# A change to a kernel

A Trainium2 kernel in Tile for eight cores. Each change is traced through the code before it is run; then its result is given, and at the end why.

## The inputs

From the reference program:

~~~python
kernel_name = 'mk_xattn_ffn_d2_seqx_r4_316195'
~~~

The reference program's inputs, by name, type and shape, before any split over the cores:

~~~text
x: bfloat16 [16, 112, 256]
ctx_1024: bfloat16 [16, 375, 256]
L0_xattn_Wq: bfloat16 [256, 256]
L0_xattn_bq: bfloat16 [256]
L0_xattn_Wk: bfloat16 [256, 256]
L0_xattn_bk: bfloat16 [256]
L0_xattn_Wv: bfloat16 [256, 256]
L0_xattn_bv: bfloat16 [256]
L0_xattn_Wo: bfloat16 [256, 256]
L0_xattn_bo: bfloat16 [256]
L0_ffn_classifier_weight: bfloat16 [40, 256]
L0_ffn_e_score_correction_bias: bfloat16 [40]
L0_ffn_gate_up_proj: bfloat16 [40, 256, 256]
L0_ffn_down_proj: bfloat16 [32, 256, 128]
L1_xattn_Wq: bfloat16 [256, 256]
L1_xattn_bq: bfloat16 [256]
L1_xattn_Wk: bfloat16 [256, 256]
L1_xattn_bk: bfloat16 [256]
L1_xattn_Wv: bfloat16 [256, 256]
L1_xattn_bv: bfloat16 [256]
L1_xattn_Wp: bfloat16 [256, 256]
L1_xattn_bp: bfloat16 [256]
L1_ffn_w_gate: bfloat16 [704, 256]
L1_ffn_w_up: bfloat16 [704, 256]
L1_ffn_w_down: bfloat16 [256, 704]
~~~

## The kernel

This version passes the check below.

~~~python
from concourse import bass, mybir
AF = mybir.ActivationFunctionType
OP = mybir.AluOpType
AX = mybir.AxisListType
BF = mybir.dt.bfloat16
F16 = mybir.dt.float16
F32 = mybir.dt.float32
F32R = mybir.dt.float32r
I32 = mybir.dt.int32
NT = 112
H = 256
NC = 384
NE = 32
FF = 704
MAGIC = 4194304.0
TIE = 1.0 + 2.0 ** -21
SHIFT = (2.0, 16.0)
def input_shard_spec():
    s = ("core_a", "core_b", "hbm")
    return {"x": (s, None, None), "ctx_1024": (s, None, None)}
def kernel(tc, ins, outs):
    nc = tc.nc
    V, S, G, T = nc.vector, nc.scalar, nc.gpsimd, nc.tensor
    out = outs[0]
    with (
        tc.sbuf_pool(name="cst", bufs=1) as cst,
        tc.sbuf_pool(name="wk", bufs=2) as wk,
        tc.sbuf_pool(name="wk3", bufs=2) as wk3,
        tc.tile_pool(name="ps_s", bufs=6, space=bass.MemoryType.PSUM) as ps_s,
        tc.tile_pool(name="ps_o", bufs=2, space=bass.MemoryType.PSUM) as ps_o,
    ):
        def ps(pool, dt=F32):
            n = 512 if dt in (F32, F32R) else 1024
            return pool.tile([128, n], dt, tag="t", name="ps")
        x_in = []
        for b in range(2):
            t = cst.tile([NT, H], BF, name=f"xin{b}")
            nc.scalar.dma_start(out=t[:], in_=ins["x"][b])
            x_in.append(t)
        ctxT = cst.tile([128, 2, 2, NC], BF, name="ctxT")
        def ld_ctx(b):
            c = ins["ctx_1024"][b]
            nc.sync.dma_start_transpose(out=ctxT[:, :, b, 0:368], in_=c[0:368, :])
            nc.sync.dma_start_transpose(out=ctxT[:, :, b, 368:384], in_=c[359:375, :])
        wqT, wkT, woT = {}, {}, {}
        wvT = cst.tile([128, 2, 512], BF, name="wvT")
        def ld_w(dst, name):
            nc.sync.dma_start_transpose(out=dst, in_=ins[name][:, :])
        for L in range(2):
            wqT[L] = cst.tile([128, 2, H], BF, name=f"wqT{L}")
            wkT[L] = cst.tile([128, 2, H], BF, name=f"wkT{L}")
            woT[L] = cst.tile([128, 2, H], BF, name=f"woT{L}")
        p0, p1 = "L0_xattn_", "L1_xattn_"
        wnat = {}
        for n in (p0 + "Wk", p0 + "Wq", p0 + "Wv", p1 + "Wv", p0 + "Wo"):
            t = cst.tile([128, 2, H], BF, name="n_" + n)
            nc.scalar.dma_start(out=t[:], in_=ins[n].rearrange("(a p) h -> p a h", p=128))
            wnat[n] = t
        ld_ctx(0)
        ld_ctx(1)
        wcn = cst.tile([40, H], BF, name="wcn")
        nc.scalar.dma_start(out=wcn[:], in_=ins["L0_ffn_classifier_weight"][:, :])
        wcT = cst.tile([128, 2, 40], BF, name="wcT")
        gu = ins["L0_ffn_gate_up_proj"].rearrange("e i h -> (e i) h")
        dn = ins["L0_ffn_down_proj"].rearrange("e h i -> (e h) i")
        wgu, wdn = [], []
        for g in range(8):
            t = cst.tile([128, 2, 1024], BF, name=f"wgu{g}")
            nc.sync.dma_start_transpose(out=t[:], in_=gu[g * 1024:(g + 1) * 1024, :])
            wgu.append(t)
            t = cst.tile([128, 1, 1024], BF, name=f"wdn{g}")
            nc.sync.dma_start_transpose(out=t[:], in_=dn[g * 1024:(g + 1) * 1024, :])
            wdn.append(t)
            if g == 1:
                ld_w(wkT[1][:], p1 + "Wk")
                ld_w(wqT[1][:], p1 + "Wq")
                ld_w(woT[1][:], p1 + "Wp")
        brow = cst.tile([128, 7, H], BF, name="brow")
        G.memset(brow[:], 0.0)
        for i, n in enumerate((p0 + "bq", p0 + "bv", p1 + "bv", p0 + "bo", p1 + "bq", p1 + "bp")):
            G.dma_start(out=brow[0:1, i, :], in_=ins[n].rearrange("(o h) -> o h", o=1))
        BQ, BV, BO = (0, 4), 1, (3, 5)
        ebias = cst.tile([NT, 40], BF, name="ebias")
        G.dma_start(
            out=ebias[:],
            in_=ins["L0_ffn_e_score_correction_bias"].rearrange("(o h) -> o h", o=1).broadcast_to([NT, 40]),
        )
        fw_g = cst.tile([128, 6, H], BF, name="fw_g")
        fw_u = cst.tile([128, 6, H], BF, name="fw_u")
        fw_d = cst.tile([128, 2, 768], BF, name="fw_d")
        G.memset(fw_d[:, :, FF:768], 0.0)
        for t, n in ((fw_g, "L1_ffn_w_gate"), (fw_u, "L1_ffn_w_up")):
            G.memset(t[:, 5, :], 0.0)
            w = ins[n]
            G.dma_start(out=t[:, 0:5, :], in_=w[0:640, :].rearrange("(a p) h -> p a h", p=128))
            G.dma_start(out=t[0:64, 5, :], in_=w[640:704, :])
        G.dma_start(out=fw_d[:, :, 0:FF], in_=ins["L1_ffn_w_down"].rearrange("(a p) h -> p a h", p=128))
        onesf = cst.tile([128, 128], F32, name="onesf")
        G.memset(onesf[:], 1.0)
        identf = cst.tile([128, 128], F32, name="identf")
        G.affine_select(out=identf[:], in_=onesf[:], compare_op=OP.is_equal, fill=0.0, base=0,
                        pattern=[[-1, 128]], channel_multiplier=1)
        ident = cst.tile([128, 128], F16, name="ident")
        V.tensor_copy(out=ident[:], in_=identf[:])
        identb = cst.tile([128, 128], BF, name="identb")
        V.tensor_copy(out=identb[:], in_=identf[:])
        ones = cst.tile([128, 128], BF, name="ones")
        V.memset(ones[:], 1.0)
        mhalf = cst.tile([128, 1], F32, name="mhalf")
        V.memset(mhalf[:], -0.5)
        ma = cst.tile([128, 1], F32, name="ma")
        mb = cst.tile([128, 1], F32, name="mb")
        cmask = cst.tile([128, 1], F32, name="cmask")
        G.affine_select(out=ma[:], in_=onesf[:, 0:1], compare_op=OP.is_ge, fill=0.0, base=111,
                        pattern=[[0, 1]], channel_multiplier=-1)
        G.affine_select(out=mb[:], in_=onesf[:, 0:1], compare_op=OP.is_ge, fill=0.0, base=-121,
                        pattern=[[0, 1]], channel_multiplier=1)
        V.tensor_tensor(out=cmask[:], in0=ma[:], in1=mb[:], op=OP.add)
        pidx = cst.tile([128, 1], I32, name="pidx")
        G.iota(pidx[:], pattern=[[0, 1]], base=0, channel_multiplier=1)
        pand = cst.tile([128, 1], I32, name="pand")
        V.tensor_single_scalar(out=pand[:], in_=pidx[:], scalar=16, op=OP.bitwise_and)
        pf = cst.tile([128, 1], F32, name="pf")
        V.tensor_copy(out=pf[:], in_=pand[:])
        qmask = cst.tile([128, 2, 2], F32, name="qmask")
        for L, sc in ((0, 0.25), (1, -0.25)):
            V.tensor_scalar(out=qmask[:, L, 1:2], in0=pf[:], scalar1=sc / 16.0, scalar2=None, op0=OP.mult)
            V.tensor_scalar(out=qmask[:, L, 0:1], in0=pf[:], scalar1=-sc / 16.0, scalar2=sc, op0=OP.mult, op1=OP.add)
        selc = cst.tile([128, 32], F32, name="selc")
        G.tensor_tensor(out=selc[:], in0=identf[:, 0:32], in1=identf[:, 32:64], op=OP.add)
        sel = cst.tile([128, 32], F16, name="sel")
        G.tensor_copy(out=sel[:], in_=selc[:])
        kT = {}
        vt = {}
        e_t = {}
        for L in range(2):
            for b in range(2):
                kT[L, b] = cst.tile([128, 2, NC], F32R if L == 0 else F16, name=f"kT{L}{b}")
                v = cst.tile([128, 3, 16, 17], F16, name=f"v{L}{b}")
                V.memset(v[:, 0:2, :, 16:17], 1.0)
                V.tensor_copy(out=v[:, 2, :, 16], in_=cmask[:].broadcast_to([128, 16]))
                vt[L, b] = v
        for b in range(2):
            t = cst.tile([128, 2, 12 * 224 + 16], BF, name=f"e{b}")
            G.memset(t[:, :, 12 * 224:], 0.0)
            e_t[b] = t
        whl = [cst.tile([NT, 128], F16, name=f"whl{b}") for b in range(2)]
        for b in range(2):
            V.memset(whl[b][:, 64:128], 0.0)
        def layernorm(x, b, hl):
            st = wk.tile([NT, 6], F32, name="st")
            mv = wk.tile([NT, 2], F32, name="mv")
            rs = wk.tile([NT, 2], F32, name="rs")
            V.bn_stats(out=st[:], in_=x[:])
            V.bn_aggr(out=mv[:], in_=st[:])
            V.tensor_scalar(out=rs[:, 0:1], in0=mv[:, 1:2], scalar1=1e-5, scalar2=None, op0=OP.add)
            G.tensor_tensor(out=rs[:, 1:2], in0=rs[:, 0:1], in1=mhalf[:NT, :], op=OP.pow)
            xn = wk.tile([NT, H], F32, name="xn")
            xh = wk.tile([NT, 2, H], F16, name="xh")
            def norm(o):
                V.tensor_scalar(out=o, in0=x[:], scalar1=mv[:, 0:1], scalar2=rs[:, 1:2],
                                op0=OP.subtract, op1=OP.mult)
            if hl:
                norm(xh[:, 0, :])
            norm(xn[:])
            if hl:
                V.tensor_tensor(out=xh[:, 1, :], in0=xn[:], in1=xh[:, 0, :], op=OP.subtract)
            return xn, xh
        def transposed(src, dt=F16, nb=4, dst=None, cols=NT):
            p = ps(ps_s, dt)
            for i in range(nb):
                T.transpose(p[:, i * NT:(i + 1) * NT], src[:, i * 128:(i + 1) * 128],
                            (ident if dt == F16 else identb)[:NT, :NT])
            V.tensor_copy(out=dst[:, 0:nb * NT], in_=p[:, 0:nb * NT])
        def pe_w(name, dst, eng):
            p = ps(ps_s, BF)
            pv = p[:, 0:512].rearrange("p (k r) -> p k r", k=2)
            for k in range(2):
                for a in range(2):
                    T.transpose(pv[:, k, a * 128:(a + 1) * 128], wnat[name][:, a, k * 128:(k + 1) * 128], identb[:])
            eng(out=dst, in_=pv)
        def pe_wc():
            p = ps(ps_s, BF)
            for k in range(2):
                T.transpose(p[:, k * 40:(k + 1) * 40], wcn[:, k * 128:(k + 1) * 128], identb[:40, :40])
            V.tensor_copy(out=wcT[:].rearrange("p k e -> p (k e)"), in_=p[:, 0:80])
        def kv_proj(L, b):
            for m in range(2):
                p = ps(ps_s)
                for k in range(2):
                    T.matmul(p[:, :NC], wkT[L][:, k, m * 128:(m + 1) * 128], ctxT[:, k, b, :],
                             start=k == 0, stop=k == 1)
                S.copy(out=kT[L, b][:, m, :], in_=p[:, :NC])
                yield
        def v_proj(b):
            for blk in range(3):
                p = ps(ps_s)
                for k in range(2):
                    T.matmul(p[:], ctxT[:, k, b, blk * 128:(blk + 1) * 128], wvT[:, k, :],
                             start=k == 0, stop=False)
                T.matmul(p[:], ones[:], brow[:, BV:BV + 2, :].rearrange("p a h -> p (a h)"), start=False, stop=True)
                for L in range(2):
                    src = p[:, L * 256:(L + 1) * 256].rearrange("p (h d) -> p h d", d=16)
                    if blk == 2:
                        S.activation(out=vt[L, b][:, blk, :, 0:16], in_=src, func=AF.Copy, scale=cmask[:])
                    else:
                        V.tensor_copy(out=vt[L, b][:, blk, :, 0:16], in_=src)
                yield
        def attention(L, b, x, x_new):
            xn, xh = layernorm(x, b, True)
            xT = wk.tile([128, 4 * NT], F16, name="xT")
            transposed(xh[:].rearrange("p a h -> p (a h)"), dst=xT)
            qp = wk.tile([128, 2, 2, NT], F32R if L == 0 else F16, name=f"qp{L}")
            pq = ps(ps_s)
            for m in range(2):
                o = pq[:, m * NT:(m + 1) * NT]
                for i in range(4):
                    T.matmul(o, wqT[L][:, i % 2, m * 128:(m + 1) * 128], xT[:, i * NT:(i + 1) * NT],
                             start=i == 0, stop=False)
                T.matmul(o, brow[:, BQ[L], m * 128:(m + 1) * 128], ones[:, :NT], start=False, stop=True)
            for m in range(2):
                V.tensor_tensor(out=qp[:, m], in0=pq[:, m * NT:(m + 1) * NT].unsqueeze(1).broadcast_to([128, 2, NT]),
                                in1=qmask[:, L, :].unsqueeze(2).broadcast_to([128, 2, NT]), op=OP.mult)
            yield
            e = e_t[b][:].bitcast(F16) if L == 0 else e_t[b][:]
            ev = [e[:, m, 0:12 * 224].rearrange("p (j k c) -> p j k c", j=4, k=3) for m in range(2)]
            po = ps(ps_o)
            for m in range(2):
                for ks in ((0, 1), (2,)):
                    sp = [ps(ps_s) for _ in range(4)]
                    for i, k in enumerate(ks):
                        for j in range(4):
                            T.matmul(sp[j][:, i * 224:(i + 1) * 224],
                                     kT[L, b][32 * j:32 * j + 32, m, k * 128:(k + 1) * 128],
                                     qp[32 * j:32 * j + 32, m].rearrange("p a c -> p (a c)"),
                                     start=True, stop=True, tile_position=(32 * j, 0))
                    for j in range(4):
                        n = len(ks)
                        S.activation(out=ev[m][:, j, ks[0]:ks[0] + n, :],
                                     in_=sp[j][:, 0:n * 224].rearrange("p (k c) -> p k c", c=224),
                                     func=AF.Exp, bias=-SHIFT[L])
                    yield
                for h in range(8):
                    j, par = h // 2, h % 2
                    hd = m * 8 + h
                    for k in range(3):
                        off = (j * 3 + k) * 224 + par * NT
                        T.matmul(po[:, hd * 17:(hd + 1) * 17], e[:, m, off:off + 128], vt[L, b][:, k, hd, :],
                                 start=k == 0, stop=k == 2)
                yield
            pov = po[:NT, 0:272].rearrange("p (h d) -> p h d", d=17)
            rz = wk.tile([NT, 16], F32, name="rz")
            V.reciprocal(out=rz[:], in_=pov[:, :, 16])
            on = wk.tile([NT, H], F32, name="on")
            oh = wk.tile([NT, 2, H], F16, name="oh")
            V.tensor_tensor(out=on[:].rearrange("p (h d) -> p h d", d=16), in0=pov[:, :, 0:16],
                            in1=rz[:].unsqueeze(2).broadcast_to([NT, 16, 16]), op=OP.mult)
            S.copy(out=oh[:, 0, :], in_=on[:])
            V.tensor_tensor(out=oh[:, 1, :], in0=on[:], in1=oh[:, 0, :], op=OP.subtract)
            oT = wk.tile([128, 4 * NT], F16, name="oT")
            transposed(oh[:].rearrange("p a h -> p (a h)"), dst=oT)
            pw = ps(ps_s)
            for i in range(4):
                T.matmul(pw[:NT, :H], oT[:, i * NT:(i + 1) * NT], woT[L][:, i % 2, :], start=i == 0, stop=False)
            T.matmul(pw[:NT, :H], ones[:, :NT], brow[:, BO[L], :], start=False, stop=True)
            V.tensor_tensor(out=x_new[:], in0=pw[:NT, :H], in1=x[:], op=OP.add)
            yield
        def moe(b, x, x_new):
            xn, xh = layernorm(x, b, True)
            xT = wk.tile([128, 4 * NT], F16, name="mxT")
            transposed(xh[:].rearrange("p a h -> p (a h)"), dst=xT)
            pl = ps(ps_s)
            for i in range(4):
                T.matmul(pl[:NT, :40], xT[:, i * NT:(i + 1) * NT], wcT[:, i % 2, :], start=i == 0, stop=i == 3)
            lg = wk.tile([NT, 40], F32, name="lg")
            V.tensor_copy(out=lg[:], in_=pl[:NT, 0:40])
            sm = wk.tile([NT, 8], F32, name="sm")
            V.tensor_reduce(out=sm[:, 0:1], in_=lg[:], axis=AX.X, op=OP.max, negate=True)
            ex = wk.tile([NT, 40], F32, name="ex")
            S.activation(out=ex[:], in_=lg[:], func=AF.Exp, bias=sm[:, 0:1], accum_out=sm[:, 1:2])
            V.reciprocal(out=sm[:, 2:3], in_=sm[:, 1:2])
            bs = wk.tile([NT, 40], F32, name="bs")
            V.scalar_tensor_tensor(out=bs[:], in0=ex[:], scalar=sm[:, 2:3], in1=ebias[:], op0=OP.mult, op1=OP.add)
            m8 = wk.tile([NT, 8], F32, name="m8")
            V.max(out=m8[:], in_=bs[:])
            V.memset(m8[:, 6:8], -3e38)
            mr = wk.tile([NT, 40], F32, name="mr")
            V.match_replace(out=mr[:], in_to_replace=m8[:], in_values=bs[:], imm_value=-1e30)
            V.tensor_tensor(out=mr[:], in0=mr[:], in1=bs[:], op=OP.is_lt)
            V.tensor_scalar(out=ex[:], in0=ex[:], scalar1=sm[:, 2:3], scalar2=2.5, op0=OP.mult, op1=OP.mult)
            w = wk.tile([NT, 40], F32, name="w")
            V.tensor_tensor(out=w[:], in0=ex[:], in1=mr[:], op=OP.mult)
            V.tensor_copy(out=whl[b][:, 0:32], in_=w[:, 0:32])
            V.tensor_tensor(out=whl[b][:, 32:64], in0=w[:, 0:32], in1=whl[b][:, 0:32], op=OP.subtract)
            V.tensor_reduce(out=sm[:, 3:4], in_=w[:, 32:40], axis=AX.X, op=OP.add)
            pt = ps(ps_s, F16)
            T.transpose(pt[:, :NT], whl[b][:], ident[:NT, :NT])
            wT = wk.tile([128, NT], F16, name="wT")
            V.tensor_copy(out=wT[:], in_=pt[:, :NT])
            base = wk.tile([NT, H], F32, name="base")
            V.scalar_tensor_tensor(out=base[:], in0=xn[:], scalar=sm[:, 3:4], in1=x[:], op0=OP.mult, op1=OP.add)
            yield
            acc = ps(ps_o)
            pend = None
            def down(g, hh, hl):
                for e in range(4):
                    for i, t in enumerate((hh, hl)):
                        T.matmul(acc[:NT, :H], t[:, e * NT:(e + 1) * NT], wdn[g][:, 0, e * 256:(e + 1) * 256],
                                 start=g == 0 and e == 0 and i == 0, stop=g == 7 and e == 3 and i == 1)
            for g in range(8):
                pg, pu, pw = ps(ps_s), ps(ps_s), ps(ps_s)
                for u, p in ((0, pg), (1, pu)):
                    for e in range(4):
                        c = e * 256 + u * 128
                        for i in range(4):
                            T.matmul(p[:, e * NT:(e + 1) * NT], wgu[g][:, i % 2, c:c + 128],
                                     xT[:, i * NT:(i + 1) * NT], start=i == 0, stop=i == 3)
                for e in range(4):
                    T.matmul(pw[:, e * NT:(e + 1) * NT], sel[:, g * 4 + e:g * 4 + e + 1].broadcast_to([128, 128]), wT[:], start=True, stop=True)
                n = 4 * NT
                wb = wk3.tile([128, n], F32, name="wb")
                S.copy(out=wb[:], in_=pw[:, :n])
                sg = wk3.tile([128, n], F32, name="sg")
                S.activation(out=sg[:], in_=pg[:, :n], func=AF.Tanh, scale=0.5)
                t1 = wk3.tile([128, n], F32, name="t1")
                V.scalar_tensor_tensor(out=t1[:], in0=sg[:], scalar=1.0, in1=pu[:, :n], op0=OP.add, op1=OP.mult)
                G.tensor_tensor(out=wb[:], in0=t1[:], in1=wb[:], op=OP.mult)
                h = wk3.tile([128, n], F32, name="h")
                V.scalar_tensor_tensor(out=h[:], in0=wb[:], scalar=0.5, in1=pg[:, :n], op0=OP.mult, op1=OP.mult)
                hh = wk3.tile([128, n], F16, name="hh")
                S.copy(out=hh[:], in_=h[:])
                hl = wk3.tile([128, n], F16, name="hl")
                V.tensor_tensor(out=hl[:], in0=h[:], in1=hh[:], op=OP.subtract)
                if pend:
                    down(*pend)
                pend = (g, hh, hl)
                yield
            down(*pend)
            V.tensor_tensor(out=x_new[:], in0=acc[:NT, :H], in1=base[:], op=OP.add)
            yield
        def fq(src, dst, P, nb, pool, M):
            n = nb * 16
            def b3(t):
                return t.rearrange("p (a c) -> p a c", c=16)
            am = pool.tile([P, nb], F32, name="fq_am")
            V.tensor_reduce(out=am[:], in_=b3(src), axis=AX.X, op=OP.max, apply_absolute_value=True)
            sc = pool.tile([P, nb], F32, name="fq_sc")
            V.tensor_scalar(out=sc[:], in0=am[:], scalar1=TIE / 6.0, scalar2=1e-12, op0=OP.mult, op1=OP.max)
            iv = pool.tile([P, nb], F32, name="fq_iv")
            V.reciprocal(out=iv[:], in_=sc[:])
            y = pool.tile([P, n], F32, name="fq_y")
            M.tensor_tensor(out=b3(y[:]), in0=b3(src), in1=iv[:].unsqueeze(2).broadcast_to([P, nb, 16]), op=OP.mult)
            u = pool.tile([P, n], F32, name="fq_u")
            S.activation(out=u[:], in_=y[:], func=AF.Abs, scale=MAGIC)
            V.scalar_tensor_tensor(out=y[:], in0=u[:], scalar=1.25 * MAGIC, in1=y[:], op0=OP.max, op1=OP.add)
            V.scalar_tensor_tensor(out=y[:], in0=u[:], scalar=1.25 * MAGIC, in1=y[:], op0=OP.max, op1=OP.subtract)
            V.tensor_scalar(out=sc[:], in0=am[:], scalar1=-1.0 / 6.0, scalar2=-1e-12, op0=OP.mult, op1=OP.min)
            M.tensor_tensor(out=b3(dst), in0=b3(y[:]), in1=sc[:].unsqueeze(2).broadcast_to([P, nb, 16]), op=OP.mult)
        fgT = cst.tile([128, 2, 768], F16, name="fgT")
        fuT = cst.tile([128, 2, 768], F16, name="fuT")
        fdT = cst.tile([128, 6, H], BF, name="fdT")
        def ffn_weights():
            for t, dT in ((fw_g, fgT), (fw_u, fuT)):
                q = t[:].bitcast(F16)
                for a in range(0, 6, 2):
                    fq(t[:, a:a + 2, :].rearrange("p a h -> p (a h)"), q[:, a:a + 2, :].rearrange("p a h -> p (a h)"),
                       128, 32, wk, G)
                    for i in (a, a + 1):
                        nc.sync.dma_start_transpose(out=dT[:, :, i * 128:(i + 1) * 128], in_=q[:, i, :])
                    yield
            q = fw_d
            for a in range(2):
                for c in range(2):
                    fq(fw_d[:, a, c * 352:(c + 1) * 352], q[:, a, c * 352:(c + 1) * 352], 128, 22, wk, G)
                nc.sync.dma_start_transpose(out=fdT[:, :, a * 128:(a + 1) * 128], in_=q[:, a, :])
                yield
        mine = cst.tile([NT, 2, H], BF, name="mine")
        def ffn(b, x):
            xn, _ = layernorm(x, b, False)
            xq = wk.tile([NT, H], F16, name="xq")
            fq(xn[:], xq[:], NT, 16, wk, V)
            xT = wk.tile([128, 2 * NT], F16, name="fxT")
            transposed(xq[:], nb=2, dst=xT)
            yield
            pp = []
            for wT_ in (fgT, fuT):
                for c in range(2):
                    p = ps(ps_s)
                    for k in range(2):
                        T.matmul(p[:NT, :352], xT[:, k * NT:(k + 1) * NT], wT_[:, k, c * 352:(c + 1) * 352],
                                 start=k == 0, stop=k == 1)
                    pp.append(p)
            hq = wk.tile([NT, 768], BF, name="hq")
            V.memset(hq[:, FF:768], 0.0)
            for c in range(2):
                sg = wk.tile([NT, 352], F32, name="fsg")
                S.activation(out=sg[:], in_=pp[c][:NT, :352], func=AF.Tanh, scale=0.5)
                h = wk.tile([NT, 352], F32, name="fh")
                V.scalar_tensor_tensor(out=sg[:], in0=sg[:], scalar=1.0, in1=pp[2 + c][:NT, :352],
                                       op0=OP.add, op1=OP.mult)
                V.scalar_tensor_tensor(out=h[:], in0=sg[:], scalar=0.5, in1=pp[c][:NT, :352],
                                       op0=OP.mult, op1=OP.mult)
                fq(h[:], hq[:, c * 352:(c + 1) * 352], NT, 22, wk, V)
            yield
            hT = wk.tile([128, 6 * NT], BF, name="hT")
            transposed(hq[:], dt=BF, nb=6, dst=hT)
            pd = ps(ps_s)
            for k in range(6):
                T.matmul(pd[:NT, :H], hT[:, k * NT:(k + 1) * NT], fdT[:, k, :], start=k == 0, stop=k == 5)
            V.tensor_tensor(out=mine[:, b, :], in0=pd[:NT, :H], in1=x[:], op=OP.add)
            yield
        def run(*gens):
            gens = list(gens)
            while gens:
                for g in list(gens):
                    try:
                        next(g)
                    except StopIteration:
                        gens.remove(g)
        xs = {(i, b): cst.tile([NT, H], F32, name=f"x{i}{b}") for i in range(1, 4) for b in range(2)}
        pe_w(p0 + "Wk", wkT[0][:], V.tensor_copy)
        pe_w(p0 + "Wq", wqT[0][:], S.copy)
        run(kv_proj(0, 0))
        pe_w(p0 + "Wv", wvT[:, :, 0:256], V.tensor_copy)
        pe_w(p1 + "Wv", wvT[:, :, 256:512], S.copy)
        run(v_proj(0))
        pe_w(p0 + "Wo", woT[0][:], V.tensor_copy)
        run(attention(0, 0, x_in[0], xs[1, 0]))
        run(kv_proj(0, 1))
        run(v_proj(1))
        pe_wc()
        run(attention(0, 1, x_in[1], xs[1, 1]), moe(0, xs[1, 0], xs[2, 0]))
        run(kv_proj(1, 0), kv_proj(1, 1))
        run(attention(1, 0, xs[2, 0], xs[3, 0]), moe(1, xs[1, 1], xs[2, 1]))
        run(ffn_weights())
        run(attention(1, 1, xs[2, 1], xs[3, 1]), ffn(0, xs[3, 0]))
        run(ffn(1, xs[3, 1]))
        every = cst.tile([NT, 8, 2 * H], BF, name="every")
        with tc.collective(replica_groups=[list(range(8))], shared_outs=[every[:]], sems=1) as cc:
            (recv,) = cc.sems
            cc.remote_dma_broadcast_einops(every[:], mine[:].rearrange("p a h -> p (a h)"), remote_sem=recv,
                                           repeat="R p f -> S p R f")
            cc.wait_inc(recv, 16, acquire=[every[:]])
        ov = out.rearrange("(r b) t h -> t r b h", b=2)
        ev = every[:].rearrange("p r (b h) -> p r b h", b=2)
        nc.sync.dma_start(out=ov, in_=ev)
~~~

## The check

Each version is built for the chip and then run in the instruction-level simulator with its race detector on. The run must end, and the outputs must be finite and agree with the reference within bounds. A version can fail by a data race, a semaphore race, a deadlock, NaN or inf, wrong values, a read of memory that it has not written, or a refusal by the build. The simulator fills memory that was never written with NaN and refuses most reads of bytes that still belong to an earlier tile. Tile gives a tile its slot at its first write; tiles of one tag take their slots in the order in which the code first writes them, while other ready work may be reordered; a deadlock over slots is found when the kernel is built.

## Change 1, to the kernel above

~~~diff
--- before.py
+++ after.py
@@ -26,12 +26,48 @@
         tc.sbuf_pool(name="cst", bufs=1) as cst,
         tc.sbuf_pool(name="wk", bufs=2) as wk,
         tc.sbuf_pool(name="wk3", bufs=2) as wk3,
-        tc.tile_pool(name="ps_s", bufs=6, space=bass.MemoryType.PSUM) as ps_s,
-        tc.tile_pool(name="ps_o", bufs=2, space=bass.MemoryType.PSUM) as ps_o,
+        tc.tile_pool(name="ps_s", bufs=2, space=bass.MemoryType.PSUM) as ps_s,
+        tc.tile_pool(name="ps_o", bufs=1, space=bass.MemoryType.PSUM) as ps_o,
+        tc.tile_pool(name="ps_g", bufs=3, space=bass.MemoryType.PSUM) as ps_g,
+        tc.tile_pool(name="ps_w", bufs=1, space=bass.MemoryType.PSUM) as ps_w,
+        tc.tile_pool(name="ps_a", bufs=1, space=bass.MemoryType.PSUM) as ps_a,
     ):
         def ps(pool, dt=F32):
             n = 512 if dt in (F32, F32R) else 1024
             return pool.tile([128, n], dt, tag="t", name="ps")
+        onesf = cst.tile([128, 128], F32, name="onesf")
+        G.memset(onesf[:], 1.0)
+        identf = cst.tile([128, 128], F32, name="identf")
+        G.affine_select(out=identf[:], in_=onesf[:], compare_op=OP.is_equal, fill=0.0, base=0,
+                        pattern=[[-1, 128]], channel_multiplier=1)
+        ident = cst.tile([128, 128], F16, name="ident")
+        V.tensor_copy(out=ident[:], in_=identf[:])
+        identb = cst.tile([128, 128], BF, name="identb")
+        V.tensor_copy(out=identb[:], in_=identf[:])
+        mhalf = cst.tile([128, 1], F32, name="mhalf")
+        V.memset(mhalf[:], -0.5)
+        ma = cst.tile([128, 1], F32, name="ma")
+        mb = cst.tile([128, 1], F32, name="mb")
+        cmask = cst.tile([128, 1], F32, name="cmask")
+        G.affine_select(out=ma[:], in_=onesf[:, 0:1], compare_op=OP.is_ge, fill=0.0, base=111,
+                        pattern=[[0, 1]], channel_multiplier=-1)
+        G.affine_select(out=mb[:], in_=onesf[:, 0:1], compare_op=OP.is_ge, fill=0.0, base=-121,
+                        pattern=[[0, 1]], channel_multiplier=1)
+        V.tensor_tensor(out=cmask[:], in0=ma[:], in1=mb[:], op=OP.add)
+        pidx = cst.tile([128, 1], I32, name="pidx")
+        G.iota(pidx[:], pattern=[[0, 1]], base=0, channel_multiplier=1)
+        pand = cst.tile([128, 1], I32, name="pand")
+        V.tensor_single_scalar(out=pand[:], in_=pidx[:], scalar=16, op=OP.bitwise_and)
+        pf = cst.tile([128, 1], F32, name="pf")
+        V.tensor_copy(out=pf[:], in_=pand[:])
+        qmask = cst.tile([128, 2, 2], F32, name="qmask")
+        for L, sc in ((0, 0.25), (1, -0.25)):
+            V.tensor_scalar(out=qmask[:, L, 1:2], in0=pf[:], scalar1=sc / 16.0, scalar2=None, op0=OP.mult)
+            V.tensor_scalar(out=qmask[:, L, 0:1], in0=pf[:], scalar1=-sc / 16.0, scalar2=sc, op0=OP.mult, op1=OP.add)
+        selc = cst.tile([128, 32], F32, name="selc")
+        G.tensor_tensor(out=selc[:], in0=identf[:, 0:32], in1=identf[:, 32:64], op=OP.add)
+        sel = cst.tile([128, 32], F16, name="sel")
+        G.tensor_copy(out=sel[:], in_=selc[:])
         x_in = []
         for b in range(2):
             t = cst.tile([NT, H], BF, name=f"xin{b}")
@@ -61,6 +97,40 @@
         wcn = cst.tile([40, H], BF, name="wcn")
         nc.scalar.dma_start(out=wcn[:], in_=ins["L0_ffn_classifier_weight"][:, :])
         wcT = cst.tile([128, 2, 40], BF, name="wcT")
+        bcol = cst.tile([128, 4, 2], BF, name="bcol")
+        bqc = cst.tile([128, 4, 2], F32, name="bqc")
+        bob = cst.tile([NT, 2, H], BF, name="bob")
+        bof = [cst.tile([NT, H], F32, name=f"bof{L}") for L in range(2)]
+        ebias = cst.tile([NT, 40], BF, name="ebias")
+        def ld_bias():
+            for i, n in enumerate((p0 + "bq", p0 + "bv", p1 + "bq", p1 + "bv")):
+                nc.scalar.dma_start(out=bcol[:, i, :], in_=ins[n].rearrange("(m p) -> p m", p=128))
+            for i, n in enumerate((p0 + "bo", p1 + "bp")):
+                nc.scalar.dma_start(out=bob[:, i, :],
+                                    in_=ins[n].rearrange("(o h) -> o h", o=1).broadcast_to([NT, H]))
+            nc.scalar.dma_start(
+                out=ebias[:],
+                in_=ins["L0_ffn_e_score_correction_bias"].rearrange("(o h) -> o h", o=1).broadcast_to([NT, 40]),
+            )
+            G.tensor_copy(out=bqc[:], in_=bcol[:])
+        def out_bias(L, pool):
+            p = ps(pool)
+            for m in range(2):
+                T.matmul(p[:NT, :H], bcol[:, 2 * L + 1, m:m + 1].broadcast_to([128, NT]), woT[L][:, m, :],
+                         start=m == 0, stop=m == 1)
+            V.tensor_tensor(out=bof[L][:], in0=p[:NT, :H], in1=bob[:, L, :], op=OP.add)
+        fw_g = cst.tile([128, 6, H], BF, name="fw_g")
+        fw_u = cst.tile([128, 6, H], BF, name="fw_u")
+        fw_d = cst.tile([128, 2, 768], BF, name="fw_d")
+        def ld_ffn():
+            G.memset(fw_d[:, :, FF:768], 0.0)
+            for t, n in ((fw_g, "L1_ffn_w_gate"), (fw_u, "L1_ffn_w_up")):
+                G.memset(t[:, 5, :], 0.0)
+                w = ins[n]
+                nc.sync.dma_start(out=t[:, 0:5, :], in_=w[0:640, :].rearrange("(a p) h -> p a h", p=128))
+                nc.sync.dma_start(out=t[0:64, 5, :], in_=w[640:704, :])
+            nc.sync.dma_start(out=fw_d[:, :, 0:FF], in_=ins["L1_ffn_w_down"].rearrange("(a p) h -> p a h", p=128))
+        ld_bias()
         gu = ins["L0_ffn_gate_up_proj"].rearrange("e i h -> (e i) h")
         dn = ins["L0_ffn_down_proj"].rearrange("e h i -> (e h) i")
         wgu, wdn = [], []
@@ -75,71 +145,18 @@
                 ld_w(wkT[1][:], p1 + "Wk")
                 ld_w(wqT[1][:], p1 + "Wq")
                 ld_w(woT[1][:], p1 + "Wp")
-        brow = cst.tile([128, 7, H], BF, name="brow")
-        G.memset(brow[:], 0.0)
-        for i, n in enumerate((p0 + "bq", p0 + "bv", p1 + "bv", p0 + "bo", p1 + "bq", p1 + "bp")):
-            G.dma_start(out=brow[0:1, i, :], in_=ins[n].rearrange("(o h) -> o h", o=1))
-        BQ, BV, BO = (0, 4), 1, (3, 5)
-        ebias = cst.tile([NT, 40], BF, name="ebias")
-        G.dma_start(
-            out=ebias[:],
-            in_=ins["L0_ffn_e_score_correction_bias"].rearrange("(o h) -> o h", o=1).broadcast_to([NT, 40]),
-        )
-        fw_g = cst.tile([128, 6, H], BF, name="fw_g")
-        fw_u = cst.tile([128, 6, H], BF, name="fw_u")
-        fw_d = cst.tile([128, 2, 768], BF, name="fw_d")
-        G.memset(fw_d[:, :, FF:768], 0.0)
-        for t, n in ((fw_g, "L1_ffn_w_gate"), (fw_u, "L1_ffn_w_up")):
-            G.memset(t[:, 5, :], 0.0)
-            w = ins[n]
-            G.dma_start(out=t[:, 0:5, :], in_=w[0:640, :].rearrange("(a p) h -> p a h", p=128))
-            G.dma_start(out=t[0:64, 5, :], in_=w[640:704, :])
-        G.dma_start(out=fw_d[:, :, 0:FF], in_=ins["L1_ffn_w_down"].rearrange("(a p) h -> p a h", p=128))
-        onesf = cst.tile([128, 128], F32, name="onesf")
-        G.memset(onesf[:], 1.0)
-        identf = cst.tile([128, 128], F32, name="identf")
-        G.affine_select(out=identf[:], in_=onesf[:], compare_op=OP.is_equal, fill=0.0, base=0,
-                        pattern=[[-1, 128]], channel_multiplier=1)
-        ident = cst.tile([128, 128], F16, name="ident")
-        V.tensor_copy(out=ident[:], in_=identf[:])
-        identb = cst.tile([128, 128], BF, name="identb")
-        V.tensor_copy(out=identb[:], in_=identf[:])
-        ones = cst.tile([128, 128], BF, name="ones")
-        V.memset(ones[:], 1.0)
-        mhalf = cst.tile([128, 1], F32, name="mhalf")
-        V.memset(mhalf[:], -0.5)
-        ma = cst.tile([128, 1], F32, name="ma")
-        mb = cst.tile([128, 1], F32, name="mb")
-        cmask = cst.tile([128, 1], F32, name="cmask")
-        G.affine_select(out=ma[:], in_=onesf[:, 0:1], compare_op=OP.is_ge, fill=0.0, base=111,
-                        pattern=[[0, 1]], channel_multiplier=-1)
-        G.affine_select(out=mb[:], in_=onesf[:, 0:1], compare_op=OP.is_ge, fill=0.0, base=-121,
-                        pattern=[[0, 1]], channel_multiplier=1)
-        V.tensor_tensor(out=cmask[:], in0=ma[:], in1=mb[:], op=OP.add)
-        pidx = cst.tile([128, 1], I32, name="pidx")
-        G.iota(pidx[:], pattern=[[0, 1]], base=0, channel_multiplier=1)
-        pand = cst.tile([128, 1], I32, name="pand")
-        V.tensor_single_scalar(out=pand[:], in_=pidx[:], scalar=16, op=OP.bitwise_and)
-        pf = cst.tile([128, 1], F32, name="pf")
-        V.tensor_copy(out=pf[:], in_=pand[:])
-        qmask = cst.tile([128, 2, 2], F32, name="qmask")
-        for L, sc in ((0, 0.25), (1, -0.25)):
-            V.tensor_scalar(out=qmask[:, L, 1:2], in0=pf[:], scalar1=sc / 16.0, scalar2=None, op0=OP.mult)
-            V.tensor_scalar(out=qmask[:, L, 0:1], in0=pf[:], scalar1=-sc / 16.0, scalar2=sc, op0=OP.mult, op1=OP.add)
-        selc = cst.tile([128, 32], F32, name="selc")
-        G.tensor_tensor(out=selc[:], in0=identf[:, 0:32], in1=identf[:, 32:64], op=OP.add)
-        sel = cst.tile([128, 32], F16, name="sel")
-        G.tensor_copy(out=sel[:], in_=selc[:])
+        ld_ffn()
         kT = {}
         vt = {}
         e_t = {}
         for L in range(2):
             for b in range(2):
                 kT[L, b] = cst.tile([128, 2, NC], F32R if L == 0 else F16, name=f"kT{L}{b}")
-                v = cst.tile([128, 3, 16, 17], F16, name=f"v{L}{b}")
-                V.memset(v[:, 0:2, :, 16:17], 1.0)
-                V.tensor_copy(out=v[:, 2, :, 16], in_=cmask[:].broadcast_to([128, 16]))
-                vt[L, b] = v
+        for b in range(2):
+            v = cst.tile([128, 3, 32, 17], F16, name=f"v{b}")
+            G.memset(v[:, 0:2, :, 16:17], 1.0)
+            G.tensor_copy(out=v[:, 2, :, 16], in_=cmask[:].broadcast_to([128, 32]))
+            vt[b] = v
         for b in range(2):
             t = cst.tile([128, 2, 12 * 224 + 16], BF, name=f"e{b}")
             G.memset(t[:, :, 12 * 224:], 0.0)
@@ -173,7 +190,7 @@
                             (ident if dt == F16 else identb)[:NT, :NT])
             V.tensor_copy(out=dst[:, 0:nb * NT], in_=p[:, 0:nb * NT])
         def pe_w(name, dst, eng):
-            p = ps(ps_s, BF)
+            p = ps(ps_g, BF)
             pv = p[:, 0:512].rearrange("p (k r) -> p k r", k=2)
             for k in range(2):
                 for a in range(2):
@@ -186,7 +203,7 @@
             V.tensor_copy(out=wcT[:].rearrange("p k e -> p (k e)"), in_=p[:, 0:80])
         def kv_proj(L, b):
             for m in range(2):
-                p = ps(ps_s)
+                p = ps(ps_g)
                 for k in range(2):
                     T.matmul(p[:, :NC], wkT[L][:, k, m * 128:(m + 1) * 128], ctxT[:, k, b, :],
                              start=k == 0, stop=k == 1)
@@ -194,20 +211,20 @@
                 yield
         def v_proj(b):
             for blk in range(3):
-                p = ps(ps_s)
+                p = ps(ps_g)
                 for k in range(2):
                     T.matmul(p[:], ctxT[:, k, b, blk * 128:(blk + 1) * 128], wvT[:, k, :],
-                             start=k == 0, stop=False)
-                T.matmul(p[:], ones[:], brow[:, BV:BV + 2, :].rearrange("p a h -> p (a h)"), start=False, stop=True)
-                for L in range(2):
-                    src = p[:, L * 256:(L + 1) * 256].rearrange("p (h d) -> p h d", d=16)
-                    if blk == 2:
-                        S.activation(out=vt[L, b][:, blk, :, 0:16], in_=src, func=AF.Copy, scale=cmask[:])
-                    else:
-                        V.tensor_copy(out=vt[L, b][:, blk, :, 0:16], in_=src)
+                             start=k == 0, stop=k == 1)
+                src = p[:].rearrange("p (h d) -> p h d", d=16)
+                if blk == 2:
+                    S.activation(out=vt[b][:, blk, :, 0:16], in_=src, func=AF.Copy, scale=cmask[:])
+                else:
+                    V.tensor_copy(out=vt[b][:, blk, :, 0:16], in_=src)
                 yield
         def attention(L, b, x, x_new):
             xn, xh = layernorm(x, b, True)
+            xb = wk.tile([NT, H], F32, name="xb")
+            G.tensor_tensor(out=xb[:], in0=x[:], in1=bof[L][:], op=OP.add)
             xT = wk.tile([128, 4 * NT], F16, name="xT")
             transposed(xh[:].rearrange("p a h -> p (a h)"), dst=xT)
             qp = wk.tile([128, 2, 2, NT], F32R if L == 0 else F16, name=f"qp{L}")
@@ -216,37 +233,43 @@
                 o = pq[:, m * NT:(m + 1) * NT]
                 for i in range(4):
                     T.matmul(o, wqT[L][:, i % 2, m * 128:(m + 1) * 128], xT[:, i * NT:(i + 1) * NT],
-                             start=i == 0, stop=False)
-                T.matmul(o, brow[:, BQ[L], m * 128:(m + 1) * 128], ones[:, :NT], start=False, stop=True)
+                             start=i == 0, stop=i == 3)
             for m in range(2):
-                V.tensor_tensor(out=qp[:, m], in0=pq[:, m * NT:(m + 1) * NT].unsqueeze(1).broadcast_to([128, 2, NT]),
-                                in1=qmask[:, L, :].unsqueeze(2).broadcast_to([128, 2, NT]), op=OP.mult)
+                V.scalar_tensor_tensor(
+                    out=qp[:, m], in0=pq[:, m * NT:(m + 1) * NT].unsqueeze(1).broadcast_to([128, 2, NT]),
+                    scalar=bqc[:, 2 * L, m:m + 1], in1=qmask[:, L, :].unsqueeze(2).broadcast_to([128, 2, NT]),
+                    op0=OP.add, op1=OP.mult)
             yield
             e = e_t[b][:].bitcast(F16) if L == 0 else e_t[b][:]
             ev = [e[:, m, 0:12 * 224].rearrange("p (j k c) -> p j k c", j=4, k=3) for m in range(2)]
             po = ps(ps_o)
-            for m in range(2):
-                for ks in ((0, 1), (2,)):
-                    sp = [ps(ps_s) for _ in range(4)]
-                    for i, k in enumerate(ks):
-                        for j in range(4):
+            for jp in range(2):
+                js = (2 * jp, 2 * jp + 1)
+                for combo in (((0, 0), (0, 1)), ((1, 0), (1, 1)), ((0, 2), (1, 2))):
+                    sp = {j: ps(ps_s) for j in js}
+                    for i, (m, k) in enumerate(combo):
+                        for j in js:
                             T.matmul(sp[j][:, i * 224:(i + 1) * 224],
                                      kT[L, b][32 * j:32 * j + 32, m, k * 128:(k + 1) * 128],
                                      qp[32 * j:32 * j + 32, m].rearrange("p a c -> p (a c)"),
                                      start=True, stop=True, tile_position=(32 * j, 0))
-                    for j in range(4):
-                        n = len(ks)
-                        S.activation(out=ev[m][:, j, ks[0]:ks[0] + n, :],
-                                     in_=sp[j][:, 0:n * 224].rearrange("p (k c) -> p k c", c=224),
+                    for j in js:
+                        m0, k0 = combo[0]
+                        if m0 == combo[1][0]:
+                            dst = ev[m0][:, j, 0:2, :]
+                        else:
+                            c0 = (j * 3 + 2) * 224
+                            dst = e[:, :, c0:c0 + 224]
+                        S.activation(out=dst, in_=sp[j][:, 0:448].rearrange("p (k c) -> p k c", c=224),
                                      func=AF.Exp, bias=-SHIFT[L])
-                    yield
-                for h in range(8):
-                    j, par = h // 2, h % 2
-                    hd = m * 8 + h
-                    for k in range(3):
-                        off = (j * 3 + k) * 224 + par * NT
-                        T.matmul(po[:, hd * 17:(hd + 1) * 17], e[:, m, off:off + 128], vt[L, b][:, k, hd, :],
-                                 start=k == 0, stop=k == 2)
+                for m in range(2):
+                    for h in range(4 * jp, 4 * jp + 4):
+                        j, par = h // 2, h % 2
+                        hd = m * 8 + h
+                        for k in range(3):
+                            off = (j * 3 + k) * 224 + par * NT
+                            T.matmul(po[:, hd * 17:(hd + 1) * 17], e[:, m, off:off + 128],
+                                     vt[b][:, k, L * 16 + hd, :], start=k == 0, stop=k == 2)
                 yield
             pov = po[:NT, 0:272].rearrange("p (h d) -> p h d", d=17)
             rz = wk.tile([NT, 16], F32, name="rz")
@@ -261,9 +284,8 @@
             transposed(oh[:].rearrange("p a h -> p (a h)"), dst=oT)
             pw = ps(ps_s)
             for i in range(4):
-                T.matmul(pw[:NT, :H], oT[:, i * NT:(i + 1) * NT], woT[L][:, i % 2, :], start=i == 0, stop=False)
-            T.matmul(pw[:NT, :H], ones[:, :NT], brow[:, BO[L], :], start=False, stop=True)
-            V.tensor_tensor(out=x_new[:], in0=pw[:NT, :H], in1=x[:], op=OP.add)
+                T.matmul(pw[:NT, :H], oT[:, i * NT:(i + 1) * NT], woT[L][:, i % 2, :], start=i == 0, stop=i == 3)
+            V.tensor_tensor(out=x_new[:], in0=pw[:NT, :H], in1=xb[:], op=OP.add)
             yield
         def moe(b, x, x_new):
             xn, xh = layernorm(x, b, True)
@@ -287,12 +309,13 @@
             mr = wk.tile([NT, 40], F32, name="mr")
             V.match_replace(out=mr[:], in_to_replace=m8[:], in_values=bs[:], imm_value=-1e30)
             V.tensor_tensor(out=mr[:], in0=mr[:], in1=bs[:], op=OP.is_lt)
-            V.tensor_scalar(out=ex[:], in0=ex[:], scalar1=sm[:, 2:3], scalar2=2.5, op0=OP.mult, op1=OP.mult)
+            V.tensor_scalar(out=ex[:], in0=ex[:], scalar1=sm[:, 2:3], scalar2=1.25, op0=OP.mult, op1=OP.mult)
             w = wk.tile([NT, 40], F32, name="w")
             V.tensor_tensor(out=w[:], in0=ex[:], in1=mr[:], op=OP.mult)
             V.tensor_copy(out=whl[b][:, 0:32], in_=w[:, 0:32])
             V.tensor_tensor(out=whl[b][:, 32:64], in0=w[:, 0:32], in1=whl[b][:, 0:32], op=OP.subtract)
             V.tensor_reduce(out=sm[:, 3:4], in_=w[:, 32:40], axis=AX.X, op=OP.add)
+            V.tensor_scalar(out=sm[:, 3:4], in0=sm[:, 3:4], scalar1=2.0, scalar2=None, op0=OP.mult)
             pt = ps(ps_s, F16)
             T.transpose(pt[:, :NT], whl[b][:], ident[:NT, :NT])
             wT = wk.tile([128, NT], F16, name="wT")
@@ -300,7 +323,7 @@
             base = wk.tile([NT, H], F32, name="base")
             V.scalar_tensor_tensor(out=base[:], in0=xn[:], scalar=sm[:, 3:4], in1=x[:], op0=OP.mult, op1=OP.add)
             yield
-            acc = ps(ps_o)
+            acc = ps(ps_a)
             pend = None
             def down(g, hh, hl):
                 for e in range(4):
@@ -308,7 +331,7 @@
                         T.matmul(acc[:NT, :H], t[:, e * NT:(e + 1) * NT], wdn[g][:, 0, e * 256:(e + 1) * 256],
                                  start=g == 0 and e == 0 and i == 0, stop=g == 7 and e == 3 and i == 1)
             for g in range(8):
-                pg, pu, pw = ps(ps_s), ps(ps_s), ps(ps_s)
+                pg, pu, pw = ps(ps_g), ps(ps_g), ps(ps_w)
                 for u, p in ((0, pg), (1, pu)):
                     for e in range(4):
                         c = e * 256 + u * 128
@@ -318,19 +341,17 @@
                 for e in range(4):
                     T.matmul(pw[:, e * NT:(e + 1) * NT], sel[:, g * 4 + e:g * 4 + e + 1].broadcast_to([128, 128]), wT[:], start=True, stop=True)
                 n = 4 * NT
-                wb = wk3.tile([128, n], F32, name="wb")
-                S.copy(out=wb[:], in_=pw[:, :n])
                 sg = wk3.tile([128, n], F32, name="sg")
                 S.activation(out=sg[:], in_=pg[:, :n], func=AF.Tanh, scale=0.5)
-                t1 = wk3.tile([128, n], F32, name="t1")
-                V.scalar_tensor_tensor(out=t1[:], in0=sg[:], scalar=1.0, in1=pu[:, :n], op0=OP.add, op1=OP.mult)
-                G.tensor_tensor(out=wb[:], in0=t1[:], in1=wb[:], op=OP.mult)
+                t0 = wk3.tile([128, n], F32, name="t0")
+                V.scalar_tensor_tensor(out=t0[:], in0=sg[:], scalar=1.0, in1=pg[:, :n], op0=OP.add, op1=OP.mult)
+                V.tensor_tensor(out=t0[:], in0=t0[:], in1=pu[:, :n], op=OP.mult)
                 h = wk3.tile([128, n], F32, name="h")
-                V.scalar_tensor_tensor(out=h[:], in0=wb[:], scalar=0.5, in1=pg[:, :n], op0=OP.mult, op1=OP.mult)
+                V.tensor_tensor(out=h[:], in0=t0[:], in1=pw[:, :n], op=OP.mult)
                 hh = wk3.tile([128, n], F16, name="hh")
                 S.copy(out=hh[:], in_=h[:])
                 hl = wk3.tile([128, n], F16, name="hl")
-                V.tensor_tensor(out=hl[:], in0=h[:], in1=hh[:], op=OP.subtract)
+                G.tensor_tensor(out=hl[:], in0=h[:], in1=hh[:], op=OP.subtract)
                 if pend:
                     down(*pend)
                 pend = (g, hh, hl)
@@ -375,30 +396,29 @@
                 nc.sync.dma_start_transpose(out=fdT[:, :, a * 128:(a + 1) * 128], in_=q[:, a, :])
                 yield
         mine = cst.tile([NT, 2, H], BF, name="mine")
-        def ffn(b, x):
+        def ffn(b, x, pools):
             xn, _ = layernorm(x, b, False)
             xq = wk.tile([NT, H], F16, name="xq")
             fq(xn[:], xq[:], NT, 16, wk, V)
             xT = wk.tile([128, 2 * NT], F16, name="fxT")
             transposed(xq[:], nb=2, dst=xT)
             yield
-            pp = []
-            for wT_ in (fgT, fuT):
-                for c in range(2):
-                    p = ps(ps_s)
+            hq = wk.tile([NT, 768], BF, name="hq")
+            V.memset(hq[:, FF:768], 0.0)
+            for c in range(2):
+                pp = []
+                for wT_ in (fgT, fuT):
+                    p = ps(pools[c])
                     for k in range(2):
                         T.matmul(p[:NT, :352], xT[:, k * NT:(k + 1) * NT], wT_[:, k, c * 352:(c + 1) * 352],
                                  start=k == 0, stop=k == 1)
                     pp.append(p)
-            hq = wk.tile([NT, 768], BF, name="hq")
-            V.memset(hq[:, FF:768], 0.0)
-            for c in range(2):
                 sg = wk.tile([NT, 352], F32, name="fsg")
-                S.activation(out=sg[:], in_=pp[c][:NT, :352], func=AF.Tanh, scale=0.5)
+                S.activation(out=sg[:], in_=pp[0][:NT, :352], func=AF.Tanh, scale=0.5)
                 h = wk.tile([NT, 352], F32, name="fh")
-                V.scalar_tensor_tensor(out=sg[:], in0=sg[:], scalar=1.0, in1=pp[2 + c][:NT, :352],
+                V.scalar_tensor_tensor(out=sg[:], in0=sg[:], scalar=1.0, in1=pp[0][:NT, :352],
                                        op0=OP.add, op1=OP.mult)
-                V.scalar_tensor_tensor(out=h[:], in0=sg[:], scalar=0.5, in1=pp[c][:NT, :352],
+                V.scalar_tensor_tensor(out=h[:], in0=sg[:], scalar=0.5, in1=pp[1][:NT, :352],
                                        op0=OP.mult, op1=OP.mult)
                 fq(h[:], hq[:, c * 352:(c + 1) * 352], NT, 22, wk, V)
             yield
@@ -419,22 +439,27 @@
                         gens.remove(g)
         xs = {(i, b): cst.tile([NT, H], F32, name=f"x{i}{b}") for i in range(1, 4) for b in range(2)}
         pe_w(p0 + "Wk", wkT[0][:], V.tensor_copy)
-        pe_w(p0 + "Wq", wqT[0][:], S.copy)
         run(kv_proj(0, 0))
+        pe_w(p0 + "Wq", wqT[0][:], V.tensor_copy)
         pe_w(p0 + "Wv", wvT[:, :, 0:256], V.tensor_copy)
         pe_w(p1 + "Wv", wvT[:, :, 256:512], S.copy)
         run(v_proj(0))
         pe_w(p0 + "Wo", woT[0][:], V.tensor_copy)
+        out_bias(0, ps_w)
         run(attention(0, 0, x_in[0], xs[1, 0]))
         run(kv_proj(0, 1))
         run(v_proj(1))
         pe_wc()
-        run(attention(0, 1, x_in[1], xs[1, 1]), moe(0, xs[1, 0], xs[2, 0]))
+        run(attention(0, 1, x_in[1], xs[1, 1]))
         run(kv_proj(1, 0), kv_proj(1, 1))
-        run(attention(1, 0, xs[2, 0], xs[3, 0]), moe(1, xs[1, 1], xs[2, 1]))
+        out_bias(1, ps_w)
+        run(moe(0, xs[1, 0], xs[2, 0]))
+        run(attention(1, 0, xs[2, 0], xs[3, 0]))
+        run(moe(1, xs[1, 1], xs[2, 1]))
         run(ffn_weights())
-        run(attention(1, 1, xs[2, 1], xs[3, 1]), ffn(0, xs[3, 0]))
-        run(ffn(1, xs[3, 1]))
+        run(ffn(0, xs[3, 0], (ps_s, ps_s)))
+        run(attention(1, 1, xs[2, 1], xs[3, 1]))
+        run(ffn(1, xs[3, 1], (ps_s, ps_g)))
         every = cst.tile([NT, 8, 2 * H], BF, name="every")
         with tc.collective(replica_groups=[list(range(8))], shared_outs=[every[:]], sems=1) as cc:
             (recv,) = cc.sems
~~~

### Trace

1. Diff in order.
- Pools: `ps_s` 6→2 banks, `ps_o` 2→1, new `ps_g` 3, `ps_w` 1, `ps_a` 1.
- Constants move up; `ones` goes.
- `bcol`, `bqc`, `bob`, `bof` replace `brow`; `out_bias` and `ld_ffn` added, with loads on scalar/sync.
- `vt` becomes one tile per batch, 32 heads × 17.
- `pe_w`, `kv_proj`, `v_proj` use `ps_g`; the v bias leaves the matmul.
- Attention: `xb`, query bias through `scalar_tensor_tensor`, loops reordered by pairs `jp`, `e` written in combos.
- MoE: 1.25 scale, `sm` doubled, `wb`/`t1` gone, `t0` added, `hl` on GpSimd.
- `ffn` takes pools; the run order becomes mostly serial.

2. Banks. 2+1+3+1+1 = 8 tiles of 2 KiB, equal to the eight banks of a partition. A BF tile of 1024 columns is also 2 KiB. This fits.

3. Do the biases land right? `bcol[p, i, m]` holds b[m*128+p], in order bq0, bv0, bq1, bv1. `bqc[:, 2 * L, m:m+1]` is therefore bq of layer L on the feature partition, and (q+bq)·mask equals the old product. The operands are one PSUM tensor, one SBUF tensor and an fp32 [128,1] scalar, all starting at partition 0; legal. The strided source of `bcol` costs one descriptor per element, as the Trainium skill's DMA page says of a strided last dim, far under its limit. `bcol` is written by four DMAs before `G.tensor_copy(out=bqc[:]...)`, and Tile orders them.

4. Is dropping bv from `v_proj` exact? The output is Σp·v/Σp, where the masked column 16 supplies Σp. Adding bv to each unmasked v adds exactly bv after division. `out_bias` computes Σ over m of bcol[:, 2L+1, m]·woT[L][:, m, :], which is Wo·bv, and adds bo. `woT[0]` is written by `pe_w` before `out_bias(0, ps_w)`; `woT[1]` by the transpose DMA at g == 1. `xb` carries x + bof to the last add. Equal within rounding.

5. `vt[b]`: columns 0..255 of `wvT` are layer 0 and 256..511 layer 1, so head index L*16+hd matches `vt[b][:, k, L * 16 + hd, :]`. Column 16 is set for blocks 0 and 1 by memset and for block 2 by `cmask` over 32 heads. All 17 columns have a writer.

6. Slots of `ps_s` = 2. Attention takes them in order: transpose, pq, then two `sp` per combo. A combo's two tiles are freed by its two Exps, which depend only on that combo's matmuls and, through their writes to `e`, on value matmuls earlier in the code. Combo 2's matmuls wait for combo 1's Exps; nothing earlier on the PE queue waits for combo 2. No cycle. Row tiles j and j+1 sit in separate tiles, hence separate banks, and reuse by rows 64 and 96 follows the Exp's read.

7. MoE slots. g=0: pg, pu in ps_g slots 0, 1. g=1: pg slot 2, pu slot 0, freed after `t0` has read pg(0). g=7 rotates likewise. `pw` of g+1 waits for h of g, which needs g's matmuls and, for the `wk3` slots, only work of earlier g. `down(0)` is issued in g=1, before hh of g=2 asks for hh slot 0 again. Closed. Arithmetic: (tanh+1)·pg·pu·w with w scaled 1.25 equals the old 0.5 and 2.5; `sm[:, 3:4]` times 2.0 restores 2.5. `hl` on GpSimd reads and writes SBUF only. Each Vector op has one PSUM tensor.

8. `ffn` pools: with (ps_s, ps_s), c=0 takes two tiles, freed after h of c=0, and c=1 takes two more. That h does not need c=1. Closed.

9. Exp destinations. Combos one and two write `ev[m0][:, j, 0:2, :]`, k=0,1. The third writes `e[:, :, c0:c0 + 224]` with c0=(j*3+2)*224, where i=0 is m=0 and i=1 is m=1. Sizes are [128,2,224] on both sides. For jp=0, j=0,1 this fills columns 0..1343 of each m.

10. Which columns do the value matmuls read? The lhsT is `e[:, m, off:off + 128]` with `off = (j * 3 + k) * 224 + par * NT`. It is 128 wide though only 112 query columns belong to a head.
- jp=0, m=0, h=0, k=0: off 0, reads 0..127, written.
- h=1, k=0: off 112, reads 112..239, written.
- h=3, k=1: j=1, off 4*224+112 = 1008, reads 1008..1135, written.
- h=3, k=2: off 5*224+112 = 1232, reads 1232..1359.
Are columns 1344..1359 written by then? They are the first 16 of block 6, j=2, k=0, whose Exp is in jp=1, after these matmuls in the code. The memset covers only `t[:, :, 12 * 224:]`, columns 2688 on. In the old order all four j of an m were exponentiated before the head loop, so this overhang was always written. Now it is not.

11. Could earlier data fill it? The first use is `attention(0, 0, ...)`, and `e_t[0]` is a bufs=1 constant tile with only the tail set. There is no other writer. Tile cannot move the later Exp ahead of the read: code order makes it a write after that read. The same read recurs at m=1, and for `e_t[1]` in `attention(0, 1)`. The layer 1 passes find old layer 0 values there instead.

12. Does it matter numerically? Columns 112..127 of lhsT feed only output partitions 112..127 of `po`, and `pov` takes `po[:NT, ...]`. The final values would not depend on it, but the matmul still reads never-written SBUF, which the simulator holds as NaN, and partitions 112..127 receive NaN. The check counts such a read as a failure.

13. Weighing: biases, slots, banks and scaling close. The 16-column overhang at h=3, k=2 of the first attention occurs on every schedule and comes before any output. The forecast is a read of unwritten memory, possibly reported as a NaN in the matmul.

Verdict before the run: it reads memory that it has not written, or goes out of bounds (chance of passing: 6 in 100).

### Result

The version read memory that it had not written, or went out of bounds.

~~~text
concourse.bass_interp.WorkerFailure: Worker process crashed during simulation: 1 (exit code 1), 2 (exit code 1), 3 (exit code 1), 4 (exit code 1), 5 (exit code 1), 6 (exit code 1), 7 (exit code 1), 8 (exit code 1)
Worker 1 raised RuntimeError: Attempt to read data for sbuf tensor e0_248 (id: 68) accessed memory that's partially uninitialized
(The other workers' errors are in this exception's `raised`, and on stderr.)
~~~

## Trying a fix

Steps 10 to 12 found it: the "partially uninitialized" tensor e0_248 is `name=f"e{b}"` for b = 0, whose columns 1344..1359 are read at j=1, k=2 before the jp=1 Exps. The repair here stops that overhang; 112 columns per head suffice, since `pov` takes `po[:NT, ...]`.

~~~diff
--- before.py
+++ after.py
@@ -269,5 +269,5 @@
                         for k in range(3):
                             off = (j * 3 + k) * 224 + par * NT
-                            T.matmul(po[:, hd * 17:(hd + 1) * 17], e[:, m, off:off + 128],
+                            T.matmul(po[:NT, hd * 17:(hd + 1) * 17], e[:, m, off:off + NT],
                                      vt[b][:, k, L * 16 + hd, :], start=k == 0, stop=k == 2)
                 yield
~~~

The widest read of the jp=0 pass is now 1232..1343, all written by its three combos; the jp=1 pass ends at 2687. Rows 112..127 of `po` stay unwritten, but `pov` is the only reader and stops at row 111. No tile or bank is added. What remains is a second fault that the crash hid, in the two-slot `ps_s` rotation or in the moved biases; the trace closes both, so a pass is likely. Chance of passing: 88 in 100.

The patched version passed the check.

The run confirms that the overhanging read, which the message names for `e0_248` and which the code repeats for `e_t[1]`, was the only fault the check met: with `e[:, m, off:off + NT]` everything else in the change passes, though not run on a chip. The patch cures the fault by removing the overhang in both layers and both batches. It gives up the 128-column stationary slice and with it the need for the memset of `t[:, :, 12 * 224:]`, which it leaves in place unread. No other printed read of `e` needs mending.

## Why change 1 failed

The deciding rule, that a plain matmul's read of unwritten bytes is refused whether or not its result is used, comes from the check, the message and the code. Before the change all four j of an m were exponentiated ahead of its head loop, and the memset tail covered the last slice. By the code a chip would not be harmed: columns 112..127 feed only output partitions 112..127, which `pov` never takes. Not run on a chip.

The trace in hindsight. Steps 10 and 11 decided it, and their offsets, Exp ranges and missing writer hold. One step is false in part. Step 12: "partitions 112..127 receive NaN". The simulator refused the read with a RuntimeError, so no value reached PSUM. Step 13's "possibly reported as a NaN in the matmul" is settled the same way. The other closures, on biases, bank slots and the 1.25 scaling, agree with the patched version, which passes with those lines unchanged.

To carry over. When a loop that fills a buffer is split into parts with reads between them, compute the full width of each read, including padding beyond the useful columns, and check that the neighbouring block it spills into has already been written.
